# A change to a kernel

A Trainium2 kernel in raw Bass. Each change is traced through the code before it is run; then its result is given, and at the end why.

## The inputs

From the reference program:

~~~python
kernel_name = 'mk_macaron_d1_jaxref_r8_a52be8'
_drawn_inputs = setup_inputs
def setup_inputs(seed: int=0):
    np.random.seed(seed)
    _w = jnp.asarray
    def _L0_attn_setup():
        import jax, jax.numpy as jnp
        import numpy as np
        E = 256
        H = 3
        key = jax.random.key(seed)
        ks = jax.random.split(key, 6)
        B, N = (4, 256)
        x = jax.random.normal(ks[0], (B, N, E), dtype=jnp.float32)
        Wq = jax.random.normal(ks[1], (H, E, E), dtype=jnp.float32) * 0.02
        Wk = jax.random.normal(ks[2], (H, E, E), dtype=jnp.float32) * 0.02
        Wv = jax.random.normal(ks[3], (H, E, E), dtype=jnp.float32) * 0.02
        fc_w = jax.random.normal(ks[4], (E, E), dtype=jnp.float32) * 0.02
        fc_b = jax.random.normal(ks[5], (E,), dtype=jnp.float32) * 0.02
        return {'x': x, 'Wq': Wq, 'Wk': Wk, 'Wv': Wv, 'fc_w': fc_w, 'fc_b': fc_b}
    _L0_attn_in = _L0_attn_setup()
    def _L0_ffn_setup():
        import jax, jax.numpy as jnp
        import numpy as np
        B, S, H = (1, 128, 256)
        F = 128
        E = 16
        K = 2
        NS = 1
        ROUTE_SCALE = 1.0
        key = jax.random.key(seed)
        ks = jax.random.split(key, 8)
        def w(k, shape, fan_in):
            return jax.random.normal(k, shape, jnp.float32) * fan_in ** (-0.5)
        return {'hidden_states': jax.random.normal(ks[0], (B, S, H), jnp.float32), 'gate_w': w(ks[1], (H, E), H), 'expert_bias': jnp.zeros((E,), jnp.float32), 'shared_gate_w': w(ks[2], (H, F * NS), H), 'shared_up_w': w(ks[3], (H, F * NS), H), 'shared_down_w': w(ks[4], (F * NS, H), F * NS), 'experts_gate_up': w(ks[5], (E, H, 2 * F), H), 'experts_down': w(ks[6], (E, F, H), F)}
    _L0_ffn_in = _L0_ffn_setup()
    _d = {'L0_attn_x': _L0_attn_in['x'], 'L0_attn_Wq': _L0_attn_in['Wq'], 'L0_attn_Wk': _L0_attn_in['Wk'], 'L0_attn_Wv': _L0_attn_in['Wv'], 'L0_attn_fc_w': _L0_attn_in['fc_w'], 'L0_attn_fc_b': _L0_attn_in['fc_b'], 'L0_ffn_gate_w': _L0_ffn_in['gate_w'], 'L0_ffn_expert_bias': _L0_ffn_in['expert_bias'], 'L0_ffn_shared_gate_w': _L0_ffn_in['shared_gate_w'], 'L0_ffn_shared_up_w': _L0_ffn_in['shared_up_w'], 'L0_ffn_shared_down_w': _L0_ffn_in['shared_down_w'], 'L0_ffn_experts_gate_up': _L0_ffn_in['experts_gate_up'], 'L0_ffn_experts_down': _L0_ffn_in['experts_down']}
    _x0 = _d['L0_attn_x']
    _d['L0_attn_x'] = jax.random.normal(jax.random.fold_in(jax.random.key(seed), 1), (4, 512, 256), dtype=_x0.dtype)
    del _x0
    return _d
def setup_inputs(seed=0):
    import zlib
    import numpy as np
    out = dict(_drawn_inputs(seed))
    spreads = {'L0_ffn_expert_bias': (0.0, 0.1)}
    factors = {'L0_attn_Wq': 8.0,
     'L0_attn_Wk': 8.0,
     'L0_attn_Wv': 6.719,
     'L0_attn_fc_w': 7.094,
     'L0_attn_fc_b': 4.942}
    for name, (base, spread) in spreads.items():
        noise = np.random.default_rng([zlib.crc32(name.encode()), seed]).standard_normal(out[name].shape)
        drawn = base * np.exp(spread * noise) if base else spread * noise
        out[name] = jnp.asarray(drawn.astype(out[name].dtype))
    for name, factor in factors.items():
        out[name] = (out[name] * factor).astype(out[name].dtype)
    return out
~~~

## The kernel

This version passes the check below. Parts that the changes do not touch are left out, as marked.

~~~python
from contextlib import ExitStack
import numpy as np
import concourse.bass as bass
from concourse import mybir
F32 = mybir.dt.float32
F32R = mybir.dt.float32r
F16 = mybir.dt.float16
I32 = mybir.dt.int32
U32 = mybir.dt.uint32
ALU = mybir.AluOpType
ACT = mybir.ActivationFunctionType
AX = mybir.AxisListType.X
P = 128
BANK = 512
def tiles_per_word(experts):
    return 24 // (experts.bit_length() - 1)
# ... lines 17 to 19 left out
def macaron(nc, x_in, w_pack, wq, wk, wv, fc_t, fc_b, gate, bias, pack, out):
    B, N, H = x_in.shape
    T = B * N
    NT = T // P
    TB = N // P
    KH = H // P
    NW = w_pack.shape[0]
    E = NW - 1
# ... lines 28 to 41 left out
    SLOT_TILES = T * TOPK // P + E - 1
    EPS = 1e-5
    WCOLS = KH * 2 * F + H
    GU = 2 * F
    PER_LOAD = 4
    AT_LOADS = -(-SLOT_TILES // PER_LOAD)
    IN_SLAB = "a place in a slab: the expert is at most E - 1 and a rank at most the tokens routed so far"
    BOUNDED = "tile_expert is a count of is_le over E ends, held at E - 1 by a min"
    Q_SCALE = 1.0 / float(np.sqrt(H))
# ... lines 51 to 57 left out
    FOLD_PLACE = (0, 1, 0, 1, 0, 0)
    NI = SLOT_TILES
    LATE_T = (B - 1) * TB
    LATE_TILES = (LATE_T * TOPK + E - 1, TB * TOPK + E - 1)
    SPLIT_TILE = LATE_TILES[0]
    TILES = (NI, sum(LATE_TILES))
    BASE = (0, NI)
    DONE = (NI, NI + TILES[1])
    STEPS = tuple(n + LAG for n in TILES)
    SLAB_TILES = (LATE_T + 1, TB + 1)
    SLAB = sum(SLAB_TILES) * P
    SLAB_LATE = SLAB_TILES[0] * P
    TABLE = ((0, 40, 40), (80, 104, 24))
    LATE_PLACES = 8
    PAIRS_FROM = 44
    SLAB_NORM = {(2, 12 + 2 * i): i for i in range(TB)}
    SLAB_NORM.update({(3, 2 * i): TB + i for i in range(TB)})
    SLAB_NORM.update({(3, (13, 14, 16, 18)[i]): 2 * TB + i for i in range(TB)})
    SLAB_STORE = {(2, 14 + n): [(n // 2, n % 2)] for n in range(2 * TB)}
    SLAB_STORE.update({(3, 2 + n): [(TB + n // 2, n % 2)] for n in range(2 * TB)})
    SLAB_STORE.update({(3, 14 + n): [(2 * TB + n // 2, n % 2)] for n in range(2, 2 * TB)})
    SLAB_STORE[3, 15] = [(2 * TB, 0), (2 * TB, 1)]
# ... lines 80 to 86 stand in the diff
    EARLY_COMBINED = 9
    order = [E] + list(range(E))
    PAIR = 2 * P
    BATCH_PAIRS = N // PAIR
    FRONT_PAIRS = B * BATCH_PAIRS
    units = [(b, h, m) for b in range(B) for h in range(HEADS) for m in range(TB)]
    U = len(units)
    PER_BATCH = HEADS * TB
    folds = [(is_v, head) for is_v in (False, True) for head in range(HEADS)]
    pairs_of = [(t, k) for t in range(NT) for k in range(TOPK)]
    def row_value(n):
        return 16 * (n // ROWS + 1)
    y_out_value, y_stored = [], []
    total = [0] * Y_BUFS
    for r in range(2):
        for j in range(TILES[r]):
            total[j % Y_BUFS] += 16
            y_out_value.append(total[j % Y_BUFS])
            if r == 1 and j == SPLIT_TILE - 1:
                y_stored.append(list(total))
        y_stored.append(list(total))
# ... lines 108 to 117 left out
    def stage_turn(n):
        return sum(PLACE[i] == PLACE[n] for i in LOADED[:LOADED.index(n) + 1])
    x_rows = x_in.rearrange("b (t p) h -> (b t) p h", p=P)
    out_rows = out.rearrange("b (t p) h -> (b t) p h", p=P)
    xn_dram = nc.dram_tensor("xn_dram", (T, H), F32, kind="Internal").ap()
    y_dram = nc.dram_tensor("y_dram", (TILES[1] * P, H), F32, kind="Internal").ap()
    slab_dram = nc.dram_tensor("slab_dram", (E * SLAB, H), F32, kind="Internal").ap()
    pe, act, dve, pool, sp = nc.tensor, nc.scalar, nc.vector, nc.gpsimd, nc.sync
    with ExitStack() as ctx:
# ... lines 127 to 132 left out
        x_sb = sbuf("x_sb", [P, NT, H], F32)
        w_hi = sbuf("w_hi", [P, NW * WCOLS], F32R)
        w_lo = sbuf("w_lo", [P, NW * WCOLS], F32R)
        with nc.sbuf_tensor("late_pair", [P, LATE_PLACES, H], F32) as late_pair:
            pass
        with nc.sbuf_tensor("xn_all", [P, NT, H], F32) as xn_all, nc.sbuf_tensor("x_front", [P, 2, KH, N], F32R) as x_front:
            pass
        with (nc.sbuf_tensor("pick_lane", [P, len(pairs_of), P], F16) as pick_lane,
              nc.sbuf_tensor("pick_tile", [P, NT, TOPK, SLOT_TILES + 1], F16) as pick_tile):
            pass
        a_sp = sbuf("a_sp", [P, 2, HEADS, KH, H], F32R)
        b_sp = sbuf("b_sp", [P, 2, HEADS, KH, H], F32R)
        xT = sbuf("xT", [P, 2, 2, KH, N], F32R)
        g_sp = sbuf("g_sp", [P, 2, KH, N], F32R)
        with nc.sbuf_tensor("stage_more", [P, 2048], F32) as stage_more:
            pass
        with nc.sbuf_tensor("xt_late", [P, 3, 2, KH, P], F32R) as xt_late:
            pass
        e_sp = sbuf("e_sp", [P, 2, 2, N], F32R)
        v_sp = sbuf("v_sp", [P, 2, 2, H], F32R)
        stage = sbuf("stage", [P, 2 * WCOLS], F32)
        raw = sbuf("raw", [P, 2048], F32)
        route = sbuf("route", [P, 7, NT * E], F32)
        xn = sbuf("xn", [P, 2, H], F32)
        choice = sbuf("choice", [P, NT, E], F16)
        ident = sbuf("ident", [P, P], F32)
        before = sbuf("before", [P, P], F16)
# ... lines 160 to 166 left out
        token_no = sbuf("token_no", [P, NT], F32)
# ... lines 168 to 190 left out
        slab_to = sbuf("slab_to", [P, E], F32)
        zero_at = sbuf("zero_at", [P, E], I32)
        table = sbuf("table", [P, sum(t[2] for t in TABLE) * 2], I32)
        tile_of = sbuf("tile_of", [P, 4], F32)
        softmax_row = sbuf("softmax_row", [P, 3, 2, 1], F32)
        row_max, row_sum, row_inv = (softmax_row[:, i] for i in range(3))
        bank = [ctx.enter_context(nc.psum_tensor(f"bank{i}", [P, BANK], F32)) for i in range(8)]
        fcb_sb = route[:, 6, 0:H]
        stages = [buf[:, i * WCOLS:(i + 1) * WCOLS] for buf in (stage, raw, stage_more) for i in range(2)]
        fold_in = [route[:, 0:4, :].rearrange("p (m k) h -> p m k h", m=2),
                   stage_more[:, 0:1024].rearrange("p (m k h) -> p m k h", m=2, k=KH)]
        xn_late = [raw[:, at:at + H] for at in (2 * WCOLS, 2 * WCOLS + H)]
        pair_buf = stage[:].rearrange("p (i h) -> p i h", i=PAIRS)
        xt32 = [route[:, 4 + i, :].rearrange("p (k n) -> p k n", k=KH) for i in range(2)]
        front_x = [[x_front[:], xT[:, 1], xT[:, 0], g_sp[:]], [xT[:, 0], x_front[:], g_sp[:], xT[:, 1]]]
        shared_h = [xn[:].rearrange("p i h -> p (i h)"), raw[:, 2 * WCOLS:2 * WCOLS + N]]
        shared_hT = v_sp[:].rearrange("p i s h -> p (i s h)").rearrange("p (s n) -> p s n", s=2)
        late_hT = e_sp[:].rearrange("p a s n -> p (a s n)")[:, 0:2 * N].rearrange("p (s n) -> p s n", s=2)
        score_t = [route[0:E, 4:6, :].rearrange("p i n -> p (i n)"), xn[0:E].rearrange("p i h -> p (i h)")]
        first_xn = raw[:, 0:TB * H].rearrange("p (t h) -> p t h", t=TB)
# ... lines 211 to 216 stand in the diff
        here = lane_no16[:].bitcast(F32).rearrange("p (t e) -> p t e", t=TB)
        h_buf = raw[:, 1792:2048].rearrange("p (i f) -> p i f", i=2)
        ht_rows = e_sp[:].rearrange("p a s n -> p (a s n)")[:, 12 * P:16 * P].rearrange("p (i s n) -> p i s n", s=2, n=P)
        xt_rings = [xT[:, 1].rearrange("p s k n -> p (s k n)")[:, 0:6 * KH * P].rearrange(
            "p (i s k n) -> p i s k n", s=2, k=KH, n=P), xt_late[:]]
        e32 = raw[:, 0:2 * N].rearrange("p (i n) -> p i n", i=2)
        XT_BANKS, GU_BANKS, HT_BANK, Y_BANKS, FRONT_BANK, SIDE_BANK = (0, 1), (2, 3), 4, (5, 7), 6, 7
        S_BANKS, G_BANKS, V_BANK, O_BANKS = (0, 1), (2, 6), 3, (4, 5)
        FIRST_T_BANKS, FIRST_G_BANKS = (7, 0), (1, 7)
        logits_all = bank[SIDE_BANK][:, BANK - NT * E:]
        rank = bank[FRONT_BANK][:, 0:(NT + 1) * E].rearrange("p (t e) -> p t e", t=NT + 1)
        index = bank[FRONT_BANK][:, (NT + 1) * E:(NT + 1) * E + SLOT_TILES + 1]
        PACKED_AT = (NT + 1) * E + SLOT_TILES + 1
        packed = bank[FRONT_BANK][0:1, PACKED_AT:PACKED_AT + AT_LOADS * PER_LOAD]
        expert_at = top8_at[0:1].rearrange("p t k -> p (t k)").bitcast(I32)[:, 0:AT_LOADS * PER_LOAD]
        def tiles_by_expert(i, n=1):
            v = route[:, i:i + n, :].rearrange("p n (t e) -> p n t e", t=NT)
            return v[:, 0] if n == 1 else v
        score, biased, where = tiles_by_expert(0), tiles_by_expert(1), tiles_by_expert(6)
        work = tiles_by_expert(4, TOPK)
# ... lines 237 to 256 left out
        def o_tile(q):
            return bank[O_BANKS[q // 2]][:, (q % 2) * H:(q % 2 + 1) * H]
# ... lines 259 to 294 left out
        s_slab, s_slab_late, s_zero, s_zeros, s_zero_at = (sems("s_slab", TB), sem("s_slab_late"), sem("s_zero"),
                                                           sem("s_zeros"), sem("s_zero_at"))
# ... lines 297 to 328 left out
        def pe_program():
# ... lines 330 to 443 left out
            def shared_y(r, b):
# ... lines 445 to 450 left out
                at = E * WCOLS + KH * GU
                for q in range(TB):
                    if q % 2 == 0 and (b == 2 or r == 1 and b == 3):
                        pe.wait_ge(s_ssink, 2 * c - (1 if r == 0 else 3) + q // 2)
                    m = three_pass(bank[shared_y_banks(r, b)[q // 2]][:, q % 2 * H:(q % 2 + 1) * H],
                                   [[shared_turned(r, b)[:, part, q * P:(q + 1) * P] for part in range(2)]],
                                   [[w_hi[:, at:at + H], w_lo[:, at:at + H]]])
                    if q % 2 == 1:
                        m.then_inc(s_sy, 1)
            def rank_tokens(r, late):
# ... lines 461 to 466 left out
                for t in range(t0, t1):
                    m = pe.matmul(rank[:, t + 1:NT + 1, :], ones[:],
                                  choice[:, t, :].unsqueeze(1).to_broadcast([P, NT - t, E]), start=False,
                                  stop=(t == NT - 1), skip_group_check=True)
                m.then_inc(s_rank, 1)
            def rank_again(b):
# ... lines 473 to 482 left out
                for t in range(TB):
                    m = pe.matmul(dst[:, t + 1:TB + 1, :], ones[:],
                                  choice[:, t0 + t, :].unsqueeze(1).to_broadcast([P, TB - t, E]), start=False,
# ... lines 486 to 501 left out
            def index_tokens(r):
                chunks = len(pairs_of) // CHUNK
                pe.wait_ge(s_experts, r + 1)
                for c in range(chunks):
                    pe.wait_ge(s_lane, r * chunks + c + 1)
                    pe.wait_ge(s_token, r + 1)
                    for n in range(c * CHUNK, (c + 1) * CHUNK):
                        t, k = pairs_of[n]
                        m = pe.matmul(index, pick_lane[:, n, :], pick_tile[:, t, k, :], start=(n == 0),
                                      stop=(n == len(pairs_of) - 1), skip_group_check=True)
                m.then_inc(s_inv, 1)
            def fold(n):
                at = FOLD_PLACE[n]
                pe.wait_ge(s_raw[at], 32 * FOLD_PLACE[:n + 1].count(at))
# ... lines 516 to 519 left out
                for e in range(KH):
                    for k in range(KH):
                        m = pe.matmul(bank[FRONT_BANK][:, e * H:(e + 1) * H], fold_in[at][:, 0, k, e * P:(e + 1) * P],
                                      fold_in[at][:, 1, k, :], start=(k == 0), stop=(k == KH - 1))
# ... lines 524 to 535 left out
            def first_g(f, n):
                at = slice(n * PAIR, (n + 1) * PAIR)
# ... lines 538 to 543 left out
                rhs = [[xT[:, 0, part, k, at] for part in range(2)] for k in range(KH)]
                mm = three_pass(bank[FIRST_G_BANKS[f]][:, at], lhs, rhs)
# ... lines 546 to 559 left out
            def ffn(r, between):
# ... lines 561 to 563 left out
                def pick_weights(j):
# ... lines 565 to 568 left out
                    if i % PER_LOAD == 0:
                        at = TABLE[late][0] + i
                        _, expert["at"] = nc.values_load_multi_w_load_instructions(
                            (table if r == 1 else expert_at)[0:1, at:at + PER_LOAD], engines=[mybir.EngineType.PE],
                            min_val=0, max_val=(E - 1) * WCOLS, skip_runtime_bounds_check_because=BOUNDED)
                    at0 = expert["at"][i % PER_LOAD]
                    return lambda part, at, size: (w_hi, w_lo)[part][:, bass.ds(at0 + at, size)]
                for s in range(STEPS[r]):
# ... lines 577 to 614 left out
                    if d >= 0:
# ... lines 616 to 623 left out
                        three_pass(bank[Y_BANKS[d % 2]][:, 0:H], lhs,
                                   [[w(0, KH * GU, H), w(1, KH * GU, H)]]).then_inc(s_y, 1)
# ... lines 626 to 653 left out
            def attn_values(u, b, h, m):
# ... lines 655 to 662 left out
                three_pass(bank[V_BANK][:, 0:H], lhs, rhs).then_inc(s_v, 1)
# ... lines 664 to 776 left out
        def act_program():
# ... lines 778 to 848 left out
            def fold_split(n):
# ... lines 850 to 852 left out
                act.mul(dst[:, 0, head], bank[FRONT_BANK][:, 0:KH * H].rearrange("p (k h) -> p k h", k=KH),
# ... lines 854 to 867 left out
                        act.wait_ge(s_attn_t, t - TB + 1)
                        if b >= 2 and q == 1:
                            act.wait_ge(s_v, PER_BATCH * (b - 1))
                            act.wait_ge(s_s, PER_BATCH * (b - 1))
                        elif b == 1 and q == 1:
                            act.wait_ge(s_gu, NI)
                        act.copy(xT[:, b % 2, 0, :, (q - 1) * P:q * P],
                                 bank[SIDE_BANK][:, 0:KH * P].rearrange("p (k n) -> p k n", k=KH)).then_inc(
                                     s_attn_hi, 1)
                    yield
            def ffn(r, between):
                base, NI = BASE[r], TILES[r]
                xt_ring = xt_rings[r]
                for s in range(STEPS[r]):
                    d, g, v = s - LAG, s - 1, s - H_LAG
                    if 0 <= v < NI:
                        act.wait_ge(s_hT, base + v + 1)
                        if v >= 2:
                            act.wait_ge(s_y, base + v - 1)
                        elif r == 1:
                            act.wait_ge(s_o, U)
# ... lines 889 to 894 stand in the diff
                            act.wait_ge(s_o, U if s == 2 else U - 1)
                        act.copy(xt_ring[:, s % 3, 0], bank[XT_BANKS[s % 2]][:, 0:KH * P].rearrange(
                            "p (k n) -> p k n", k=KH)).then_inc(s_xt_hi, 1)
                    if 0 <= g < NI:
                        act.wait_ge(s_gu, base + g + 1)
                        if g >= 2:
                            act.wait_ge(s_hT, base + g - 1)
                        elif r == 0:
                            act.wait_ge(s_slo, EARLY_SHARED)
                        else:
                            for i in range(2):
                                act.wait_ge(s_xn_late[i], 16 * LATE_T // 2)
                            act.wait_ge(s_prev_t, LATE_T)
                        act.activation(h_buf[:, g % 2, :], bank[GU_BANKS[g % 2]][:, 0:F], ACT.Silu).then_inc(s_silu, 1)
                    if d >= 0 and not dve_copies(r, d):
                        if dve_copies(r, d - 1):
                            act.wait_ge(s_y_copy, base + d)
                        act.wait_ge(s_y, base + d + 1)
                        if r == 0 and d in (0, 3):
                            act.wait_ge(s_wlo_dve, splits_by(14 + d // 3, True))
                        if d >= Y_BUFS:
# ... lines 916 to 918 left out
                        act.copy(y_buf[r][:, d % Y_BUFS, :], bank[Y_BANKS[d % 2]][:, 0:H]).then_inc(s_y_copy, 1)
# ... lines 920 to 1014 left out
            for u, b, h, m, early, late, nxt in attention_units():
# ... lines 1016 to 1036 left out
                act.mul(v_sp[:, i, 0, :], bank[V_BANK][:, 0:H], row_inv[:, i, :]).then_inc(s_v_hi, 1)
# ... lines 1038 to 1048 left out
        def dve_program():
# ... lines 1050 to 1055 left out
            def split_weight(n):
                cols = slice(order[n] * WCOLS, (order[n] + 1) * WCOLS)
                dve.wait_ge(s_whi, LOADED.index(n) + 1)
# ... lines 1059 to 1062 left out
            def first_scale(n):
# ... lines 1064 to 1068 left out
                dve.tensor_scalar(variance[:, cols], moments[:, cols, 1], EPS, None, ALU.add).then_inc(s_var[1], 1)
            def norm_scale(k, b):
# ... lines 1071 to 1075 left out
                dve.tensor_scalar(variance[:, cols], moments[:, cols, 1], EPS, None, ALU.add).then_inc(s_var[k], 1)
# ... lines 1077 to 1121 left out
            def shared_sink(r, b, halves=(0, 1)):
                c = r * B + b
                for half in halves:
# ... lines 1125 to 1134 left out
                    dve.scalar_tensor_tensor(out=rows, in0=bank[shared_y_banks(r, b)[half]][:].rearrange("p (i h) -> p i h", i=2), scalar=0.5,
                                             in1=rows, op0=ALU.mult, op1=ALU.add).then_inc(s_ssink, 1)
            def choose(r, t0, t1):
# ... lines 1138 to 1148 left out
                else:
                    dve.wait_ge(s_neg_exp, t1 // TB)
                    chained(dve.tensor_scalar(score[:, t0:t1], score[:, t0:t1], 1.0, None, ALU.add))
# ... lines 1152 to 1154 left out
                dve.tensor_tensor(biased[:, t0:t1], scores, bias_sb[:].unsqueeze(1).to_broadcast([P, n, E]),
                                  ALU.add).then_inc(s_biased, 1)
# ... lines 1157 to 1168 left out
                for k in range(TOPK):
# ... lines 1170 to 1172 left out
                    dve.tensor_tensor(dst, expert_nos[r].unsqueeze(1).to_broadcast([P, n, E]),
                                      top8_at[:, t0:t1, k:k + 1].to_broadcast([P, n, E]), ALU.is_equal).then_inc(
# ... lines 1175 to 1177 left out
                dve.tensor_tensor(choice[:, t0:t1], picks[r][:, 0, t0:t1],
                                  second[:, t0:t1] if r == 0 else picks[r][:, 1, t0:t1], ALU.add).then_inc(s_choice, 1)
# ... lines 1180 to 1183 left out
            def slab_rows(b):
# ... lines 1185 to 1188 left out
                dve.tensor_tensor(here, ranks[:, 0:TB, :], slab_to[:].unsqueeze(1).to_broadcast([P, TB, E]),
                                  ALU.add).then_inc(s_route, 1)
                routed += 1
                dve.wait_ge(s_route, routed)
                chained(dve.tensor_tensor(slab_to[:], slab_to[:], ranks[:, TB, :], ALU.add))
                if b == B - 1:
                    yield
                chained(dve.tensor_tensor(reach[:], picks[1][:, :, t0:t1], here.unsqueeze(1).to_broadcast([P, TOPK, TB, E]),
                                          ALU.mult))
                chained(dve.tensor_reduce(addr[:, :, t0:t1], reach[:], AX, ALU.add))
                dve.tensor_copy(addr_i[:, :, t0:t1], addr[:, :, t0:t1]).then_inc(s_addr, 1)
                yield
            def row_again(t):
                dve.wait_ge(s_slab[t % TB], 16 * TOPK * (t // TB))
                if t < TB:
                    dve.wait_ge(s_comb, NT * TOPK)
                norm_rows(slab_src[:, t % TB, :], t).then_inc(s_again, 1)
            def slab_side(u, b, late):
                t = SLAB_NORM.get((b, u % PER_BATCH * 2 + late))
                if t is not None:
# ... lines 1209 to 1215 stand in the diff
                yield
                chained(dve.tensor_tensor_scan(ends[:], unround[:], rounded[:], 0.0, ALU.add, ALU.add))
                chained(dve.tensor_scalar(tile_of[:, 2:3], ends[:, E:E + 1], float(-P), tile_start, ALU.add, ALU.min))
                chained(dve.tensor_scalar(tile_le[:, 0:E - 1], ends[:, 1:E], tile_of[:, 2:3], None, ALU.is_le))
                if late:
                    yield
                chained(dve.tensor_reduce(tile_of[:, 0:1], tile_le[:, 0:E - 1], AX, ALU.add))
                chained(dve.tensor_tensor(tile_le[:, 0:E - 1], tile_le[:, 0:E - 1], ends[:, 1:E], ALU.mult))
                chained(dve.tensor_reduce(tile_of[:, 3:4], tile_le[:, 0:E - 1], AX, ALU.max))
                chained(dve.tensor_scalar(tile_of[:, 3:4], tile_of[:, 2:3], tile_of[:, 3:4], 1.0 / P, ALU.subtract,
                                          ALU.mult))
                dve.scalar_tensor_tensor(out=tile_of[:, 1:2], in0=tile_of[:, 0:1], scalar=float(SLAB // P),
                                         in1=tile_of[:, 3:4], op0=ALU.mult, op1=ALU.add).then_inc(s_counted, 1)
                yield
            def write_table(late):
                experts_at, rows_at, n = TABLE[late]
                src = bank[FRONT_BANK if late else SIDE_BANK][0:1, 0:2 * n]
                dve.wait_ge(s_packed, 2 + late)
                dve.tensor_scalar(table[0:1, experts_at:experts_at + n], src[:, 0:n], float(WCOLS), None, ALU.mult).then_inc(
                    s_route, 1)
                nonlocal routed
                routed += 1
                dve.wait_ge(s_route, routed)
                dve.tensor_scalar(table[0:1, rows_at:rows_at + n], src[:, n:2 * n], float(P),
                                  float(SLAB_LATE if late else 0), ALU.mult, ALU.add).then_inc(s_experts, 1)
            def pair_slots(late):
                t0, t1 = (LATE_T, NT) if late else (0, LATE_T)
                shape = [P, TOPK, t1 - t0, E]
                first = SPLIT_TILE * P - SLAB_LATE if late else 0
                chained(dve.scalar_tensor_tensor(out=slab_to[:], in0=starts, scalar=float(first), in1=slab_at[:],
                                                 op0=ALU.add, op1=ALU.subtract))
                if late:
                    dve.wait_ge(s_score, 2)
                chained(dve.tensor_tensor(work[:, :, t0:t1], picks[1][:, :, t0:t1],
                                          slab_to[:].unsqueeze(1).unsqueeze(1).to_broadcast(shape), ALU.mult))
                if late:
                    yield
                chained(dve.tensor_reduce(slot[:, :, t0:t1], work[:, :, t0:t1], AX, ALU.add))
                chained(dve.tensor_tensor(slot[:, :, t0:t1], slot[:, :, t0:t1], addr[:, :, t0:t1], ALU.add))
                dve.tensor_copy(slot_i[:, :, t0:t1], slot[:, :, t0:t1]).then_inc(s_slots, 1)
                if not late:
                    chained(dve.tensor_scalar(slab_to[:], slab_at[:], float(SLAB_LATE), None, ALU.add))
                yield
            def slots(r):
                nonlocal routed
                dve.wait_ge(s_rank, 2)
                chained(dve.tensor_scalar(rounded[:, 1:], rank[:, NT, :], (P + 1) / 2.0, ROUND, ALU.max, ALU.add))
                chained(dve.tensor_tensor_scan(ends[:], unrounds[r], rounded[:], 0.0, ALU.add, ALU.add))
                chained(dve.tensor_tensor(where, rank[:, 0:NT, :], starts.unsqueeze(1).to_broadcast([P, NT, E]),
                                          ALU.add))
                chained(dve.tensor_tensor(work, picks[r], where.unsqueeze(1).to_broadcast([P, TOPK, NT, E]), ALU.mult))
                chained(dve.tensor_reduce(slot[:], work, AX, ALU.add))
                chained(dve.tensor_scalar(tiles[r], slot[:], (1 - P) / 2.0, ROUND, ALU.add, ALU.add))
                chained(dve.scalar_tensor_tensor(out=lane[:], in0=tiles[r], scalar=ROUND, in1=slot[:],
                                                 op0=ALU.subtract, op1=ALU.subtract))
            def count_experts(r):
                chained(dve.tensor_scalar(tile_les[r], end, tile_start, None, ALU.is_le))
                chained(dve.tensor_reduce(counted[r], tile_les[r], AX, ALU.add))
                dve.tensor_scalar(tile_expert, counted[r], float(E - 1), None, ALU.min).then_inc(s_counted, 1)
            def pick_tiles(r):
# ... lines 1276 to 1282 left out
                dve.tensor_tensor(pick_tile[:], tile_at[:].unsqueeze(1).unsqueeze(1).to_broadcast(shape),
                                  tiles[r].rearrange("p k t -> p t k").unsqueeze(3).to_broadcast(shape),
                                  ALU.is_equal).then_inc(s_tile_at, 1)
            def scale_tokens(r):
                dve.wait_ge(s_tile_at, r + 1)
                flat = pick_tile[:].rearrange("p t k n -> p t (k n)")
                dve.tensor_tensor(flat, flat, token_no[:].unsqueeze(2).to_broadcast([P, NT, TOPK * (SLOT_TILES + 1)]),
                                  ALU.mult).then_inc(s_token, 1)
            def pick_lanes(r, c):
                shape = [P, CHUNK // TOPK, TOPK, P]
                t0, t1 = c * CHUNK // TOPK, (c + 1) * CHUNK // TOPK
                dve.tensor_tensor(
                    pick_lane[:, c * CHUNK:(c + 1) * CHUNK, :].rearrange("p (t k) l -> p t k l", k=TOPK),
                    lane_nos[r].unsqueeze(1).unsqueeze(1).to_broadcast(shape),
                    lane[:, :, t0:t1].rearrange("p k t -> p t k").unsqueeze(3).to_broadcast(shape),
                    ALU.is_equal).then_inc(s_lane, 1)
            def experts(r):
# ... lines 1300 to 1303 left out
            def indexed(r):
                dve.wait_ge(s_inv, r + 1)
                dve.tensor_copy(gather_at[:], index).then_inc(s_indexed, 1)
            def routing_weights(r, t0, t1):
# ... lines 1308 to 1312 left out
                chained(dve.tensor_tensor(work[:, :, t0:t1], picks[r][:, :, t0:t1],
                                          score[:, t0:t1].unsqueeze(1).to_broadcast([P, TOPK, t1 - t0, E]), ALU.mult))
                chained(dve.tensor_reduce(weight[:, :, t0:t1], work[:, :, t0:t1], AX, ALU.add))
# ... lines 1316 to 1318 left out
                chained(dve.tensor_tensor(total, weight[:, 0, t0:t1], weight[:, 1, t0:t1], ALU.add))
                chained(dve.tensor_scalar(total, total, 1e-20, None, ALU.add))
# ... lines 1321 to 1326 left out
            def fold_split(n):
# ... lines 1328 to 1330 left out
                dve.scalar_tensor_tensor(out=dst[:, 1, head],
                                         in0=bank[FRONT_BANK][:, 0:KH * H].rearrange("p (k h) -> p k h", k=KH),
                                         scalar=scale, in1=dst[:, 0, head].bitcast(F32), op0=ALU.mult,
                                         op1=ALU.subtract).then_inc(s_fold_lo, 1)
            def combine(r, t, ks=range(TOPK)):
                for k in ks:
# ... lines 1337 to 1351 left out
                    dve.scalar_tensor_tensor(out=x_sb[:, t, :],
                                             in0=pair_buf[:, n % PAIRS, :] if r == 0 else late_pair[:, n % LATE_PLACES, :],
                                             scalar=weight[:, k, t:t + 1], in1=x_sb[:, t, :], op0=ALU.mult,
                                             op1=ALU.add).then_inc(s_comb, 1)
# ... lines 1356 to 1365 left out
            def first_lo(n):
                at = slice(n * PAIR, (n + 1) * PAIR)
                dve.wait_ge(s_first_hi, n + 1)
                dve.tensor_tensor(xT[:, 0, 1, :, at],
                                  bank[FIRST_T_BANKS[n]][:].rearrange("p (k n) -> p k n", k=KH),
                                  xT[:, 0, 0, :, at].bitcast(F32), ALU.subtract).then_inc(s_first_lo, 1)
# ... lines 1372 to 1414 left out
            def ffn(r, between):
                base, NI = BASE[r], TILES[r]
                xt_ring = xt_rings[r]
                for s in range(STEPS[r]):
# ... lines 1419 to 1432 left out
                    if d >= 0 and dve_copies(r, d):
# ... lines 1434 to 1436 left out
                        dve.tensor_copy(y_buf[r][:, d % Y_BUFS, :], bank[Y_BANKS[d % 2]][:, 0:H]).then_inc(s_y_copy, 1)
# ... lines 1438 to 1443 left out
            def attn_out(w):
# ... lines 1445 to 1448 left out
                for q in range(TB):
# ... lines 1450 to 1454 left out
                    dve.tensor_tensor(x_sb[:, t, :], x_sb[:, t, :], o_tile(q), ALU.add).then_inc(s_mix_add, 1)
# ... lines 1456 to 1522 left out
            chained(dve.tensor_scalar(slab_at[:], expert_no[:], float(SLAB), None, ALU.mult))
            chained(dve.tensor_copy(slab_to[:], slab_at[:]))
            chained(dve.tensor_scalar(tile_at[:], tile_at[:], float(P), ROUND, ALU.mult, ALU.add))
# ... lines 1526 to 1553 left out
            experts(0)
# ... lines 1555 to 1579 left out
            for u, b, h, m, early, late, nxt in attention_units():
# ... lines 1581 to 1598 left out
                dve.scalar_tensor_tensor(out=v_sp[:, i, 1, :], in0=bank[V_BANK][:, 0:H], scalar=row_inv[:, i, :],
# ... lines 1600 to 1632 left out
        def pool_program():
# ... lines 1634 to 1644 left out
            pool.iota(token_no[:], [[P, NT]], base=0, channel_multiplier=1, allow_small_or_imprecise_dtypes=True)
# ... lines 1646 to 1652 left out
            def split_weight(n):
                cols = slice(order[n] * WCOLS, (order[n] + 1) * WCOLS)
                pool.wait_ge(s_whi, LOADED.index(n) + 1)
# ... lines 1656 to 1665 left out
            def front_rstd(b):
                cols = slice(b * TB, (b + 1) * TB)
                pool.wait_ge(s_aggr[0], (b + 1) * TB)
                pool.tensor_scalar(variance[:, cols], moments[:, cols, 1], EPS, None, ALU.add).then_inc(s_front_var, 1)
# ... lines 1670 to 1678 left out
            def gather_pair(r, t):
# ... lines 1680 to 1687 left out
                for k in range(TOPK):
                    n = t * TOPK + k
                    at = bass.IndirectOffsetOnAxis(ap=slot_i[:, k, t:t + 1].bitcast(U32), axis=0)
                    if r == 0:
                        if n >= PAIRS:
                            pool.wait_ge(s_comb, n - PAIRS + 1)
                        pool.indirect_dma_start(pair_buf[:, n % PAIRS, :], None, y_dram[0:NI * P, :], at).then_inc(
                            s_pair[n % PAIRS], 16)
                    else:
# ... lines 1697 to 1699 left out
                            pool.wait_ge(s_xt, BASE[1] + PAIRS_FROM + n)
                        pool.indirect_dma_start(late_pair[:, n % LATE_PLACES, :], None,
                                                y_dram[0:(SPLIT_TILE if t < LATE_T else TILES[1]) * P, :], at).then_inc(
                            s_late[n % LATE_PLACES], 16)
            def slab_row(t, k):
                if k == 0 and t % TB == 0:
                    pool.wait_ge(s_addr, t // TB + 1)
                if t < LATE_T:
                    pool.wait_ge(s_again, t + 1)
                src, done = (slab_src[:, t % TB, :], s_slab[t % TB]) if t < LATE_T else (xn_all[:, t, :], s_slab_late)
                pool.indirect_dma_start(slab_dram, bass.IndirectOffsetOnAxis(
                    ap=addr_i[:, k, t:t + 1].bitcast(U32), axis=0), src, None).then_inc(done, 16)
            def slab_side(u, b, late):
                at = (b, u % PER_BATCH * 2 + late)
                for t, k in SLAB_STORE.get(at, ()):
                    slab_row(t, k)
                if at == ZEROS_AT:
                    pool.wait_ge(s_comb, NT * TOPK)
                    pool.memset(zero_rows, 0.0).then_inc(s_zeros, 1)
            def first_front():
                for t in range(TB):
# ... lines 1721 to 1726 stand in the diff
                    pool.tensor_tensor(x_sb[:, t, :], x_sb[:, t, :], fcb_sb, ALU.add).then_inc(s_fcb_add, 1)
            def attn_front(b):
                for q in range(TB + 1):
                    if q < TB:
                        gather_pair(0, b * TB + q)
                    else:
                        norm_scale(1, b)
                    yield
                for q in range(TB + 1):
                    if q > 0:
                        t = b * TB + q - 1
                        pool.wait_ge(s_xn_attn, t - TB + 1)
                        pool.tensor_tensor(x_sb[:, t, :], x_sb[:, t, :], fcb_sb, ALU.add).then_inc(s_fcb_add, 1)
                    yield
            def load(n):
                if n == 0:
                    pool.wait_ge(s_xn_out, 16 * B)
                    pool.wait_ge(s_wlo_pool, splits_by(LAST_SPLIT - 1, False))
                    pool.wait_ge(s_wlo_dve, splits_by(5, True))
                    pool.wait_ge(s_indexed, 1)
                if n == FIRST_ROWS:
# ... lines 1748 to 1762 left out
                yield
                yield from prev_front()
            for b in range(B):
                front_rstd(b)
            for n in range(NW):
                if n not in DVE_SPLITS and n != LAST_SPLIT:
                    split_weight(n)
            ffn()
            first_front()
            attn_side = [None] + [attn_front(b) for b in range(1, B)]
            ffn_side = [None] + [previous_front(b) for b in range(1, B)]
            for u, b, h, m, early, late, nxt in attention_units():
                i = u % 2
                side_pieces(u, b, attn_side, ffn_side)
                slab_side(u, b, 0)
                pool.wait_ge(s_e_hi, u + 1)
                pool.tensor_tensor(e_sp[:, i, 1, :], e32[:, i, :], e_sp[:, i, 0, :].bitcast(F32),
                                   ALU.subtract).then_inc(s_e_lo, 1)
                side_pieces_late(u, b, ffn_side)
                slab_side(u, b, 1)
# ... lines 1783 to 1788 stand in the diff
                    slab_row(t, k)
            for t in range(NT):
                gather_pair(1, t)
        def sp_program():
            clear = {}
            def load_x(b):
                sp.dma_start(x_sb[:, b * TB:(b + 1) * TB, :],
                             x_rows[b * TB:(b + 1) * TB].rearrange("t p h -> p t h")).then_inc(s_x[b], 16)
            def load_weight(n):
                turn = stage_turn(n)
                if turn > 1:
                    last = [i for i in LOADED[:LOADED.index(n)] if PLACE[i] == PLACE[n]][-1]
                    if last in DVE_SPLITS:
                        sp.wait_ge(s_wlo_dve, splits_by(last, True))
                    else:
                        sp.wait_ge(s_wlo_pool, splits_by(last, False))
                sp.dma_start(stages[PLACE[n]], w_pack[order[n]]).then_inc(s_stage[PLACE[n]], 16)
            def store_batch(b):
                sp.wait_ge(s_row_norm, (b + 1) * TB)
                sp.dma_start(xn_dram[b * N:(b + 1) * N, :].rearrange("(t p) h -> p t h", p=P),
                             xn_all[:, b * TB:(b + 1) * TB, :]).then_inc(s_xn_out, 16)
            def reload_batch(b):
                sp.wait_ge(s_g, 2 * B * HEADS)
                for i in range(2):
                    sp.wait_ge(s_xn_late[i], 16 * (b + 1) * TB // 2)
                sp.dma_start(xn_all[:, b * TB:(b + 1) * TB, :],
                             xn_dram[b * N:(b + 1) * N, :].rearrange("(t p) h -> p t h", p=P)).then_inc(s_reload, 16)
            def prev_front(b):
                for q in range(TB + 2):
                    if q < TB:
                        t = b * TB + q
                        sp.wait_ge(s_xn_prev, t + 1)
                        if t == 0:
                            for i in range(ROWS):
                                sp.wait_ge(s_row[i], row_value(NI - ROWS + (i - NI) % ROWS))
                        sp.dma_start(xn_dram[t * P:(t + 1) * P, :], xn_late[t % 2]).then_inc(s_xn_late[t % 2], 16)
                    yield
            def load_fold(n):
                is_v, head = folds[n]
                left, right = (wv[head], fc_t) if is_v else (wq[head], wk[head])
                if n == 0:
                    sp.wait_ge(s_weights, 1)
                elif n == 1:
                    sp.wait_ge(s_wlo_pool, splits_by(NW - 1, False))
                    sp.wait_ge(s_wlo_dve, splits_by(NW - 1, True))
                else:
                    sp.wait_ge(s_fold, n - 1 if n < len(folds) - 1 else n)
                at = FOLD_PLACE[n]
                sp.dma_start(fold_in[at][:, 0], left.rearrange("(k p) h -> p k h", p=P)).then_inc(s_raw[at], 16)
                sp.dma_start(fold_in[at][:, 1], right.rearrange("(k p) h -> p k h", p=P)).then_inc(s_raw[at], 16)
            def load_row(n, rows):
                late = n >= SPLIT_TILE
                i = n - SPLIT_TILE if late else n
                if n == 0:
                    sp.wait_ge(s_comb, NT * TOPK)
                    for stored in s_slab:
                        sp.wait_ge(stored, 16 * TOPK * (B - 1))
# ... lines 1846 to 1852 stand in the diff
                    _, rows["at"] = nc.values_load_multi_w_load_instructions(
                        table[0:1, at:at + PER_LOAD], engines=[mybir.EngineType.SP], min_val=0,
                        max_val=E * SLAB - P, skip_runtime_bounds_check_because=IN_SLAB)
                if n >= ROWS:
# ... lines 1857 to 1867 stand in the diff
                            max_val=E * SLAB - P, skip_runtime_bounds_check_because=IN_SLAB)
                    sp.dma_start(slab_dram[bass.ds(clear["at"][e % PER_LOAD], P), :], zero_rows).then_inc(s_zero, 16)
            def ffn(r, between):
                rows, loaded = {}, 0
                for s in range(STEPS[r]):
                    d = s - LAG
                    if r == 1:
                        while loaded < min(s + ROWS, TILES[1]):
                            load_row(loaded, rows)
                            loaded += 1
                    if d >= 0:
                        sp.wait_ge(s_y_copy, BASE[r] + d + 1)
                        if r == 1 and d == 0:
                            for i in range(PAIRS):
                                sp.wait_ge(s_pair[i], pairs_read[0][i])
                        sp.dma_start(y_dram[d * P:(d + 1) * P, :], y_buf[r][:, d % Y_BUFS, :]).then_inc(
                            s_y_out[d % Y_BUFS], 16)
                    between(s)
            def attn_front(b):
                for q in range(2 * TB + 3):
                    yield
            def previous_front(b):
                yield
                yield
                yield
                yield from prev_front(b - 1)
                yield
                yield
# ... lines 1896 to 1902 stand in the diff
                    yield
# ... lines 1904 to 1911 stand in the diff
                    if t >= AHEAD:
                        q = t - AHEAD
                        sp.wait_ge(s_comb, NT * TOPK + (q + 1) * TOPK)
                        sp.wait_ge(s_ssink, 2 * B + q // 2 + 1)
                        sp.dma_start(out_rows[q], x_sb[:, q, :]).then_inc(s_out, 16)
                    yield
            load_x(0)
            load_weight(0)
            load_weight(1)
            for b in range(1, B):
                load_x(b)
            for n in range(2, STAGES):
                load_weight(n)
            load_weight(6)
            store_batch(0)
            load_weight(7)
            store_batch(1)
            load_weight(8)
            store_batch(2)
            store_batch(3)
            for n in LOADED[9:]:
                load_weight(n)
            load_fold(0)
            sp.dma_start(fcb_sb, fc_b).then_inc(s_fcb, 16)
            def between1(s):
                if s in FOLD_LOADS:
                    load_fold(FOLD_LOADS[s])
            ffn(0, between1)
            load_fold(len(folds) - 1)
# ... lines 1941 to 1946 stand in the diff
            ffn(1, late_front)
            run(tail2())
            sp.wait_ge(s_out, 16 * NT)
        pool_program()
        sp_program()
        act_program()
        pe_program()
        dve_program()
def kernel(L0_attn_x, L0_attn_Wq, L0_attn_Wk, L0_attn_Wv, L0_attn_fc_w, L0_attn_fc_b, L0_ffn_gate_w,
           L0_ffn_expert_bias, L0_ffn_shared_gate_w, L0_ffn_shared_up_w, L0_ffn_shared_down_w,
           L0_ffn_experts_gate_up, L0_ffn_experts_down):
    import concourse.bacc as bacc
    from concourse.bass_utils import run_bass_kernel_spmd
    shared_gu = np.concatenate([L0_ffn_shared_gate_w, L0_ffn_shared_up_w], axis=1)[None]
    gate_up = np.concatenate([L0_ffn_experts_gate_up, shared_gu])
    down = np.concatenate([L0_ffn_experts_down, np.asarray(L0_ffn_shared_down_w)[None]])
    nw, hidden, gu = gate_up.shape
    gate_up = gate_up.reshape(nw, hidden // P, P, gu).transpose(0, 2, 1, 3).reshape(nw, P, -1)
    arrays = {
        "x": L0_attn_x,
        "w_pack": np.concatenate([gate_up, down], axis=2),
# ... lines 1968 to 1975 left out
    experts, per = nw - 1, tiles_per_word(nw - 1)
    tile = np.arange(P)[:, None]
    words = np.arange(-(-(L0_attn_x.shape[0] * L0_attn_x.shape[1] * 2 // P + experts - 1) // per))[None]
    arrays["pack"] = np.where(tile // per == words, float(experts) ** (tile % per), 0.0).astype(np.float32)
# ... lines 1980 to 1986 left out
~~~

## The check

Each version is built for the chip and then run in the instruction-level simulator with its race detector on. The run must end, and the outputs must be finite and agree with the reference within bounds. A version can fail by a data race, a semaphore race, a deadlock, NaN or inf, wrong values, a read of memory that it has not written, or a refusal by the build. The simulator fills memory that was never written with NaN and refuses most reads of bytes that still belong to an earlier tile.

## Change 1, to the kernel above

~~~diff
--- before.py
+++ after.py
@@ -80,7 +80,7 @@
     SCATTER_FROM = 18
     SCATTER_EVERY = 2
     ZEROS_AT = (3, 3)
-    CLEAR_STEPS = tuple(range(18, 18 + E))
+    CLEAR_UNITS = tuple(range(8, 8 + E))
     RETURN_FROM = 27
     RETURN_EVERY = 2
     COMBINE_FROM = 48
@@ -211,6 +211,7 @@
         row_buf = [raw[:, 0:1024].rearrange("p (i h) -> p i h", i=ROWS), stage[:, 0:1024].rearrange("p (i h) -> p i h", i=ROWS)]
         y_buf = [pair_buf, raw[:, 0:Y_BUFS * H].rearrange("p (i h) -> p i h", i=Y_BUFS)]
         zero_rows = stage[:, 1024:1024 + H]
+        late_zeros = xt_late[:, 0, 0].rearrange("p k n -> p (k n)").bitcast(F32)
         slab_src = stage[:, 0:1024].rearrange("p (i h) -> p i h", i=TB)
         late_logits = bank[6][:, 0:TB * E]
         addr, addr_i = tile_sb, lane[:].bitcast(I32)
@@ -889,6 +890,8 @@
                         act.copy(ht_rows[:, v % 2, 0], bank[HT_BANK][:, 0:P]).then_inc(s_hT_hi, 1)
                     if s < NI:
                         act.wait_ge(s_xt, base + s + 1)
+                        if r == 1 and s == 0:
+                            act.wait_ge(s_zero, 16 * 2 * E)
                         if s >= 3:
                             act.wait_ge(s_gu, base + s - 2)
                         elif r == 1:
@@ -1209,7 +1212,8 @@
                     row_again(t)
             def tile_table(late):
                 first = SLAB_LATE if late else 0
-                dve.tensor_scalar(zero_at[:], slab_to[:], token_no[:, 0:1], None, ALU.add).then_inc(s_zero_at, 1)
+                if not late:
+                    dve.tensor_scalar(zero_at[:], slab_to[:], token_no[:, 0:1], None, ALU.add).then_inc(s_zero_at, 1)
                 chained(dve.scalar_tensor_tensor(out=rounded[:, 1:], in0=slab_to[:], scalar=(P - 1) / 2.0 - first,
                                                  in1=slab_at[:], op0=ALU.add, op1=ALU.subtract))
                 chained(dve.tensor_scalar(rounded[:, 1:], rounded[:, 1:], (P + 1) / 2.0, ROUND, ALU.max, ALU.add))
@@ -1721,6 +1725,7 @@
                     gather_pair(0, t)
                 for n in range(BATCH_PAIRS):
                     first_rstd(n)
+                pool.memset(late_zeros, 0.0).then_inc(s_zeros, 1)
                 pool.wait_ge(s_first_xn, TB)
                 pool.wait_ge(s_fcb, 16)
                 for t in range(TB):
@@ -1783,6 +1788,7 @@
             run(ffn_side[B - 1])
             norm_scale(2, B - 1)
             pool.wait_ge(s_row_norm, NT + TB)
+            pool.wait_ge(s_zero, 16 * 2 * E)
             for t in range(LATE_T, NT):
                 for k in range(TOPK):
                     pool.wait_ge(s_xt, BASE[1] + SCATTER_FROM + SCATTER_EVERY * ((t - LATE_T) * TOPK + k))
@@ -1846,7 +1852,7 @@
                 if late and i == 0:
                     sp.wait_ge(s_slab_late, 16 * TOPK * TB)
                 if i == 0:
-                    sp.wait_ge(s_zero, 16 * (2 * E if late else E))
+                    sp.wait_ge(s_zero, 16 * 2 * E)
                     sp.wait_ge(s_experts, 2 + late)
                 if i % PER_LOAD == 0:
                     at = TABLE[late][1] + i
@@ -1857,11 +1863,15 @@
                     sp.wait_ge(s_xt, BASE[1] + n - ROWS + 1)
                 sp.dma_start(row_buf[1][:, n % ROWS, :], slab_dram[bass.ds(rows["at"][i % PER_LOAD], P), :]).then_inc(
                     s_row_late[n % ROWS], 16)
-            def clear_rest(late, experts):
-                if experts[0] == 0:
-                    sp.wait_ge(s_zero_at, 1 + late)
-                    sp.wait_ge(s_zeros, 1)
-                for e in experts:
+            def clear_late(e):
+                sp.wait_ge(s_zeros, 1)
+                at = e * SLAB + SLAB_LATE
+                sp.dma_start(slab_dram[at:at + N, :].rearrange("(t p) h -> p t h", p=P),
+                             late_zeros.unsqueeze(1).to_broadcast([P, TB, H])).then_inc(s_zero, 16)
+            def clear_rest():
+                sp.wait_ge(s_zero_at, 1)
+                sp.wait_ge(s_zeros, 2)
+                for e in range(E):
                     if e % PER_LOAD == 0:
                         _, clear["at"] = nc.values_load_multi_w_load_instructions(
                             zero_at[0:1, e:e + PER_LOAD], engines=[mybir.EngineType.SP], min_val=0,
@@ -1896,7 +1906,7 @@
                 yield
                 if b == B - 1:
                     yield
-                    clear_rest(False, range(E))
+                    clear_rest()
                     yield
                     yield
                     yield
@@ -1904,8 +1914,6 @@
             def late_front(s):
                 if s in (3, 5, 7):
                     reload_batch((s - 3) // 2)
-                if s in CLEAR_STEPS:
-                    clear_rest(True, [CLEAR_STEPS.index(s)])
             def tail2():
                 AHEAD = 2
                 for t in range(NT + AHEAD):
@@ -1941,6 +1949,8 @@
             attn_side = [None] + [attn_front(b) for b in range(1, B)]
             ffn_side = [None] + [previous_front(b) for b in range(1, B)]
             for u, b, h, m, early, late, nxt in attention_units():
+                if u in CLEAR_UNITS:
+                    clear_late(CLEAR_UNITS.index(u))
                 side_pieces(u, b, attn_side, ffn_side)
                 side_pieces_late(u, b, ffn_side)
             run(ffn_side[B - 1])
~~~

### Trace

1. Hunks, in order.
 - `CLEAR_STEPS` (ffn steps) becomes `CLEAR_UNITS = range(8, 24)`, naming attention units.
 - `late_zeros` is a new F32 view of `xt_late[:, 0, 0]`, 256 words per partition.
 - ACT in `ffn(1)`, s == 0, gains a wait `s_zero >= 16 * 2 * E` = 512.
 - `tile_table`: `zero_at` and `s_zero_at` are written only in the early call.
 - Pool `first_front` gains `memset(late_zeros)`, incrementing `s_zeros`.
 - Pool gains a wait on `s_zero` 512 before the late scatters.
 - `load_row` waits for 512 in both phases.
 - `clear_rest` splits into `clear_late(e)` (static rows, source `late_zeros`) and `clear_rest()` (waits `s_zero_at` 1, `s_zeros` 2).
 - The `clear_rest` call changes, the `late_front` clears go, and the SP attention loop calls `clear_late` for u = 8..23.

2. Constants. B = 4, N = 512, H = 256, so T = 2048, NT = 16, TB = 4, KH = 2; E = 16, TOPK = 2, HEADS = 3. U = 48, PER_BATCH = 12. SLAB_TILES = (13, 5), SLAB = 2304, SLAB_LATE = 1664.

3. Do the late clears cover every row read? `clear_late(e)` writes rows e*2304+1664 to +2175, four tiles out of five. An expert takes a token at most once, so the late batch gives it at most 512 rows. In `tile_table`, count c becomes max(c + 63.5, 64.5) rounded to a multiple of 128. For c = 0 that is 128; for c = 512, 575.5 gives 512. At most four tiles are read and at least one, all cleared. The fifth tile was only room for the dynamic 128-row clear. Spare table entries are held at the last used tile by `ends[E] - P` under a min with `tile_start`. Coverage is complete.

4. Can an early clear touch late rows? The largest early `slab_to` is 1536 past the slab start, so the clear ends at 1663, just below 1664. The areas are disjoint.

5. Late scatters write rows that `clear_late` zeroed. The Pool wait for `s_zero` 512 precedes `slab_row(t, k)` for t >= LATE_T, and 32 DMAs of 16 make exactly 512. The early scatters use rows below 1536 of each slab, which `clear_late` never writes. This order holds in DRAM.

6. Semaphore counts. The printed waits on `s_zero` all ask for the full 512, so partial completions of several DMAs cannot satisfy one wrongly, which is the hazard the Trainium skill's DMA page describes for shared semaphores. `s_zeros` rises 1 then 2 through Pool's two memsets. `clear_rest` asks 2, so `zero_rows` is written. `s_zero_at` now reaches 1, and the only printed wait asks 1.

7. Deadlock? ACT's new wait at `ffn(1)` step 0 needs SP to have issued all clears. Late ones are in the unit loop at u = 8..23, early ones in `previous_front(3)`, both before SP's `ffn(1)`. SP depends there on `s_zero_at` and `s_zeros`, produced in `first_front` and during batch 3. No printed line makes those need ACT's `ffn(1)` step 0.

8. Operands. `late_zeros` is [P, 256]; unsqueezed and broadcast it is [P, 4, 256], against `slab_dram[at:at+512]` seen as [128, 4, 256]. Both have 256-word contiguous rows, the source repeats (allowed), and the destination names each row once. The Pool memset is in SBUF, F32. Legal.

9. Who owns the bytes of `late_zeros`? `xt_late` is opened by `with nc.sbuf_tensor("xt_late", [P, 3, 2, KH, P], F32R) as xt_late: pass`, so its space is released at once and the next allocation is `e_sp = sbuf("e_sp", [P, 2, 2, N], F32R)`. `xt_late` is 1536 words, `e_sp` 2048. Is `e_sp` laid over it?

10. Existing code answers. `ht_rows` takes words 12*P:16*P = 1536..2047 of `e_sp`, precisely the part beyond `xt_late`. ACT's wait before writing the `xt_late` ring in `ffn(1)` is `act.wait_ge(s_o, U if s == 2 else U - 1)`: slots 0 and 1 (words 0..1023) are `e_sp[:, 0]`, slot 2 (1024..1535) lies in `e_sp[:, 1]`, used by the last unit u = 47. So `late_zeros`, words 0..255, is `e_sp[:, 0, 0, 0:256]`.

11. Is that part live between memset and clears? In the attention loop Pool does `pool.wait_ge(s_e_hi, u + 1)` and then subtracts `e_sp[:, i, 0, :]` with i = u % 2. Each unit therefore gets a fresh high half of 512 words. Its writer is in left-out lines, but Pool waits for it through `s_e_hi`. Even units 0, 2, ..., 46 rewrite words 0..511.

12. Run it. Pool memsets in `first_front`, before its loop. Units 0, 2, 4 and 6 overwrite the zeros. SP reaches u = 8 after `load_fold(5)`; for b = 0 its side is `None`, and `attn_front` on SP only yields, so no printed SP line ties u to the compute engines' progress. `clear_late(0)` waits only for `s_zeros >= 1`, true after the memset. Its DMA reads words 0..255 with no order against the writes of `e_sp[:, 0, 0]` at the early even units. The same holds at u = 10, and for every later clear.

13. Does a line hold the writer back until the reads finish? The only consumers of `s_zero` are ACT at `ffn(1)` step 0, Pool after the units, and SP. The diff adds nothing to the unit loop's `e_sp` writers. They cannot have waited before for these DMAs, which did not exist: the old clears on this semaphore came only in batch 3 and in `ffn(1)`. ACT's new wait protects against the ring overwrite only, after U - 1 units. The suspicion stands: a DMA source read races an engine write.

14. Could it instead show in values? Rows given probabilities instead of zero are padding; `pair_slots` addresses routed rows only, so the garbage stays finite and is never gathered. NaN or wrong output is unlikely to precede the race.

15. `stage_more[:, 0:1024]`, fold place 1, also lies on these words. Those folds are n = 1 and 3; some of Pool's waits in `gather_pair` are left out, so that order stays open. It is not needed for the verdict.

16. Forecast: the DRAM rows, counts and shapes work out. The zero source sits in `e_sp[:, 0, 0]`, which attention rewrites every second unit while sixteen DMAs read it, and the new `s_zero` waits all come after attention. No printed line orders the two, so the race detector should report this first.

Verdict before the run: it fails with a data race (chance of passing: 4 in 100).

### Result

The version read memory that it had not written, or went out of bounds.

~~~text
RuntimeError: Attempt to read data for sbuf tensor xt_late (id: 19) accessed memory that's potentially conflicting with
  - e_sp (line 128, 
~~~

## Trying a fix

Steps 9 to 13 found it: the message names `xt_late` (id: 19) as the tensor read and `e_sp`, allocated at line 128, as the conflicting owner, before its text is cut. The repair needs zeros whose bytes stay alive; `table` uses only partition 0, first written in batch 3.

~~~diff
--- before.py
+++ after.py
@@ -212,5 +212,5 @@
         y_buf = [pair_buf, raw[:, 0:Y_BUFS * H].rearrange("p (i h) -> p i h", i=Y_BUFS)]
         zero_rows = stage[:, 1024:1024 + H]
-        late_zeros = xt_late[:, 0, 0].rearrange("p k n -> p (k n)").bitcast(F32)
+        late_zeros = table[:].bitcast(F32)
         slab_src = stage[:, 0:1024].rearrange("p (i h) -> p i h", i=TB)
         late_logits = bank[6][:, 0:TB * E]
@@ -1236,4 +1236,5 @@
                 src = bank[FRONT_BANK if late else SIDE_BANK][0:1, 0:2 * n]
                 dve.wait_ge(s_packed, 2 + late)
+                dve.wait_ge(s_zero, 16 * E)
                 dve.tensor_scalar(table[0:1, experts_at:experts_at + n], src[:, 0:n], float(WCOLS), None, ALU.mult).then_inc(
                     s_route, 1)
@@ -1867,9 +1868,10 @@
                 sp.wait_ge(s_zeros, 1)
                 at = e * SLAB + SLAB_LATE
-                sp.dma_start(slab_dram[at:at + N, :].rearrange("(t p) h -> p t h", p=P),
-                             late_zeros.unsqueeze(1).to_broadcast([P, TB, H])).then_inc(s_zero, 16)
+                sp.dma_start(slab_dram[at:at + N, :].rearrange("(p t) (g h) -> p (t g) h", p=P, h=P),
+                             late_zeros.unsqueeze(1).to_broadcast([P, TB * H // P, P])).then_inc(s_zero, 16)
             def clear_rest():
                 sp.wait_ge(s_zero_at, 1)
                 sp.wait_ge(s_zeros, 2)
+                sp.wait_ge(s_zero, 16 * E)
                 for e in range(E):
                     if e % PER_LOAD == 0:
~~~

The zeros now sit in 128 live words that attention never writes, and 8 repeats fill 1024 words per partition, the same 512 rows. DVE overwrites `table` only after `s_zero` reaches 256; SP holds the early clears behind that count, so none can stand in for a late one. No SBUF space is added. Left-out uses of `table` and the reshaped transfer are the remaining risks, both modest. Chance of passing: 83 in 100.

The patched version passed the check.

The run confirms that live zeros close the fault; it was not run on a chip. The patch cures it. No run tested a hunk alone. SP's early clears now wait for all late ones. ACT's `s_zero` wait in `ffn(1)` no longer protects the zeros' source. "first written in batch 3" and "attention never writes" guess at left-out calls of `write_table` and other left-out uses of `table`.

## Why change 1 failed

The deciding rule comes from the check's text: the simulator refuses most reads, through one tensor's name, of bytes that belong to another. Before the change every clear read `zero_rows` in `stage`, whose space is not released, filled by Pool after its wait for all `NT * TOPK` combines. Which clear and which write met is not shown.

On a chip the DMA would copy softmax numerators instead of zeros (not run). The cleared rows that stay are padding, so the output might survive, but the read is truly unordered against the writes.

The trace in hindsight. Steps 9 to 12 are right about the overlay, the live range and, for the first clears, the missing order. Step 12 goes too far with "for every later clear": in batch 1 SP runs `prev_front(0)`, which waits on `s_xn_prev`, and its producer is in left-out lines, so some later clears may be ordered after the writes of earlier units. The step that went wrong is 16, "the race detector should report this first", resting on step 12, "no order against the writes". It took the missing order for the class and never asked how the simulator treats a read through one tensor's name of bytes last written through another's. The check's text names that fault apart from a race: the simulator "refuses most reads of bytes that still belong to an earlier tile". Step 11 already had `e_sp` rewriting words 0..511 at every even unit, and no printed write under `xt_late` comes between the single memset and the clears. A wait that put a clear after one of those writes would remove the race between the two, and the clear would still read another tensor's data. Step 14 looked at what rows would hold and passed over this. The patched version moves the zeros to a tensor that keeps its space and orders the next printed writer after the clears. The 512 count and the slab bounds recount correctly.

To carry over. When a change keeps a constant in a view of released space, list every write under the overlaying tensor's name between the fill and the last read. If one falls there and is ordered before a read, expect the simulator to refuse that read as another tensor's bytes.
